# A change to a kernel

A Trainium2 kernel in raw Bass. Each change is traced through the code before it is run; then its result is given, and at the end why.

## The inputs

The reference program's inputs, by name, type and shape:

~~~text
x: float32 [32, 128, 256]
ctx_1024: float32 [32, 128, 256]
mask_BxS2_ik0: int32 [32, 128]
g_xattn: float32 [2]
g_ffn: float32 [2]
L0_xattn_W_Q: float32 [256, 256]
L0_xattn_b_Q: float32 [256]
L0_xattn_W_K: float32 [256, 256]
L0_xattn_b_K: float32 [256]
L0_xattn_W_V: float32 [256, 256]
L0_xattn_b_V: float32 [256]
L0_xattn_W_O: float32 [256, 256]
L0_xattn_b_O: float32 [256]
L0_ffn_router_w: float32 [256, 8]
L0_ffn_router_b: float32 [8]
L0_ffn_W1: float32 [8, 256, 1024]
L0_ffn_b1: float32 [8, 1024]
L0_ffn_W2: float32 [8, 1024, 256]
L0_ffn_b2: float32 [8, 256]
L1_xattn_Wq: float32 [256, 256]
L1_xattn_Wk: float32 [256, 256]
L1_xattn_Wv: float32 [256, 256]
L1_ffn_router_w: float32 [8, 256]
L1_ffn_w_gate: float32 [8, 512, 256]
L1_ffn_w_up: float32 [8, 512, 256]
L1_ffn_w_down: float32 [8, 256, 512]
~~~

## The kernel

This version passes the check below. Parts that the changes do not touch are left out, as marked.

~~~python
from contextlib import ExitStack
import numpy as np
import concourse.bass as bass
from concourse import mybir
F32 = mybir.dt.float32
F32R = mybir.dt.float32r
I32 = mybir.dt.int32
U32 = mybir.dt.uint32
ACT = mybir.ActivationFunctionType
ALU = mybir.AluOpType
AX = mybir.AxisListType
B, S, D, NH, DK = 32, 128, 256, 16, 16
T = B * S
E = 8
F0, F1 = 1024, 512
G = 4
# ... lines 17 to 24 stand in the diff
W0N = 2 * F0 + 8 * D + 8
W1N = 2 * 2 * F1 + 4 * D
# ... lines 27 to 35 left out
C_ID, C_UT, C_ONE, C_CAUS = 0, 128, 256, 384
C_IOTA = 512
# ... lines 38 to 44 stand in the diff
    c = np.zeros((128, NC_), np.float32)
    p = np.arange(128)
    c[:, C_ID:C_ID + 128] = np.eye(128)
    c[:, C_UT:C_UT + 128] = p[:, None] < p[None, :]
    c[:, C_ONE:C_ONE + 128] = 1.0
    c[:, C_CAUS:C_CAUS + 128] = np.where(p[None, :] > p[:, None], NEG_R, 0.0)
# ... lines 51 to 57 stand in the diff
    c[:, C_PAD + D] = 4 * T
    return c
class Mark:
# ... lines 61 to 66 left out
    def __call__(self, *key):
        assert self.keys[self.n] == key, (self.sem.name, key, self.keys[self.n])
# ... lines 69 to 73 left out
    def up(self):
        self.n += 1
        return self.sem, 1
# ... lines 77 to 82 left out
    def wait_ge(self, sem, n):
        if n > self.been.get(sem.name, 0):
            self.eng.wait_ge(sem, n)
            self.been[sem.name] = n
# ... lines 87 to 90 left out
        self.g, self.lo, self.hi, self.n, self.key = g, lo, hi, hi - lo, (g, lo)
# ... lines 92 to 121 left out
def step(s, name):
    for b in range(B):
# ... lines 124 to 129 stand in the diff
def program(nc, A):
    ctx = ExitStack()
    with ctx:
        def sb(name, shape, dt=F32):
            return ctx.enter_context(nc.sbuf_tensor(name, shape, dt))
        def mark(name, keys, step=1):
            return Mark(ctx.enter_context(nc.semaphore(name)), keys, step)
        def chain(name):
            return Chain(ctx.enter_context(nc.semaphore(name)))
        xs_d = [nc.dram_tensor(n, (E * REG, m), F32, kind="Internal").ap() for n, m in zip(("xs_scr", "xs1_scr"), ROWS)]
        ys_d = [nc.dram_tensor("ys_scr", (2 * T, D), F32, kind="Internal").ap(), A["out"].rearrange("b s d -> (b s) d")]
        cst = sb("cst", [128, NC_])
        X = sb("X", [128, B, D])
        KXR = sb("KXR", [128, 2 * 4096], F32R)
# ... lines 144 to 146 left out
        WR = sb("WR", [128, 4, 2, 2, D], F32R)
        QR = sb("QR", [128, 2, 2, 2, 512], F32R)
# ... lines 149 to 162 left out
        xi = sb("xi", [128, 4, 2], I32)
        xg = sb("xg", [128, 4, 2])
        su = sb("su", [128, NT - KE])
        b1s = sb("b1s", [128, 2, 8])
# ... lines 167 to 182 left out
        PF = sb("PF", [128, 2, G])
        PI = sb("PI", [128, 2, 2, G], I32)
# ... lines 185 to 192 stand in the diff
        tvi = sb("tvi", [128, 2, NT], I32)
        ta = sb("ta", [128, 4, E])
        pdi = sb("pdi", [128, E], I32)
        KX = KXR[:, :].rearrange("p (r z m h k) -> p r z m h k", r=2, z=2, m=2, h=8)
        KXF = KXR[:, :].bitcast(F32).rearrange("p (r n) -> p r n", r=2)
        XS = [QR[:, r, :, 0, :] for r in range(2)]
        WH = KXR[:, 0:4096]
        WL = KXR[:, 4096:8192]
# ... lines 201 to 206 left out
        KT = U1[:, 0:4096].bitcast(F32R).rearrange("p (r b z m k) -> p r b z m k", r=2, b=G, z=2, m=2)
# ... lines 208 to 216 left out
        HB = U3[:, 0:4096].rearrange("p (r f n) -> p r f n", r=2, f=8)
        YL = U4[:, 0:6 * D].rearrange("p (r k d) -> p r k d", r=3, k=2)
        ON = U4[:, 6 * D:8 * D].rearrange("p (r d) -> p r d", r=2)
        xt = U4[:, 0:4 * ROW].rearrange("p (r a d) -> p r a d", r=2, a=2)
        yo = U4[:, 4 * ROW:4 * ROW + 4 * D].rearrange("p (r a d) -> p r a d", r=2, a=2)
        PS = [ctx.enter_context(nc.psum_tensor(f"ps{i}", [128, 512], F32)) for i in range(8)]
        SB_, PTB, OB, BK, BO_, HBK, YB = PS[0:3], PS[3:5], PS[5], PS[6], PS[7], (PS[2], PS[0], PS[1], PS[3]), PS[4:6]
        ident = cst[:, C_ID:C_ID + 128]
        oview = A["out"].rearrange("b s d -> s b d")
        xin = A["x"].rearrange("b s d -> s b d")
        def xr(g):
            return XR if g < NG - 1 else XR2
        def hs(i, z, f0, f1):
            if i % 2 == 0:
                v = PTR[:, z * 2048:(z + 1) * 2048]
            elif z == 0 or f1 <= 4:
                v = WRf[:, z * 2048:(z + 1) * 2048]
            else:
                v, f0, f1 = MKf, f0 - 4, f1 - 4
            return v[:, f0 * TS:f1 * TS].rearrange("p (f n) -> p f n", n=TS)
        LL = range(2)
        units = [(L, i) for L in LL for i in range(NU)]
        bats = [(L, b) for L in LL for b in range(B)]
        gt2 = [(L, g, t) for L in LL for g in range(NG) for t in range(2)]
        grps = [(L, g) for L in LL for g in range(NG)]
        prts = [(L,) + p.key for L in LL for p in PARTS]
        prt2 = [k + (t,) for k in prts for t in range(2)]
        tiles = [(L, i) for L in LL for i in range(NT)]
# ... lines 245 to 250 stand in the diff
        d_ctx = [mark(f"d_ctx{r}", [k for k in grps if k[1] % 2 == r], 16) for r in range(2)]
        d_mi = mark("d_mi", range(NG), 16)
        d_k = [mark(f"d_k{r}", [(L, b, h) for L, b in bats if key_queue(L, b) == r for h in range(8)], 16) for r in range(3)]
        d_yl = [mark(f"d_yl{r}", [b for b in range(B) if b % 3 == r], 16) for r in range(3)]
        d_out = mark("d_out", range(NG), 16)
        d_sc = [mark(f"d_sc{r}", [(L,) + p.key + (z, j) for L in LL for p in PARTS if p.g % 2 == r for z in range(2) for j in range(p.lo, p.hi)], 16) for r in range(2)]
        d_fw = [mark(f"d_fw{n}", tiles, 16) for n in range(4)]
# ... lines 258 to 264 stand in the diff
        s_kz = mark("s_kz", [(L, r) for L in LL for r in range(2)])
        s_wq = mark("s_wq", LL)
        WORDER = ((1, 0, 2, 3), (1, 0, 2))
        s_wh = mark("s_wh", [(L, i) for L in LL for i in WORDER[L]])
        s_wl = mark("s_wl", [(L, i) for L in LL for i in WORDER[L]])
# ... lines 270 to 285 left out
        v_yl = mark("v_yl", range(B))
        v_rs2, a_xr, p_tok, v_lg, v_sel, v_ga1, a_gx, v_ga, v_rk, v_pi = (
            mark(n, prts) for n in ("v_rs2", "a_xr", "p_tok", "v_lg", "v_sel", "v_ga1", "a_gx", "v_ga", "v_rk", "v_pi"))
        v_xr = mark("v_xr", prts)
# ... lines 290 to 300 stand in the diff
        v_c, p_c = chain("v_c"), chain("p_c")
        def w_cols(L, wb, n):
            nf, o2 = NFs[L], (2 * F0, 4 * F1)[L]
# ... lines 304 to 306 left out
            half = nf * D // 2
# ... lines 308 to 347 left out
        before, place = {}, {}
        for L in LL:
# ... lines 350 to 374 left out
                w.wait_ge(*before[use])
        def ct_low(L, g):
# ... lines 377 to 387 stand in the diff
            e.matmul(o, wh, xl, start=False, stop=False)
            return e.matmul(o, wl, xh, start=False, stop=done)
        def pe_proj(e, L, bank, wi, src, m):
# ... lines 391 to 394 left out
        def pe_turn(e, w, L, g, t):
            w.wait_ge(*v_ln1[L, g])
            w.wait_ge(*d_cst[0])
            bank = place[L, "xt", g, t]
# ... lines 399 to 401 left out
        def pe_query(e, w, L, g, m):
            w.wait_ge(*s_wl[L, 0])
            w.wait_ge(*v_xt[L, g, 1])
            pe_proj(e, L, place[L, "q", g, m], 0, XT, m).then_inc(*m_q(L, g, m))
        def pe_key(e, w, L, g, m):
            w.wait_ge(*s_wl[L, 1])
            w.wait_ge(*ct_low(L, g))
            pe_proj(e, L, place[L, "k", g, m], 1, CT, m).then_inc(*m_k(L, g, m))
# ... lines 410 to 448 left out
        def pe_step(e, w, L, s):
            if 0 <= s < NU:
                i, bank = s, pt_place["p", s]
# ... lines 452 to 456 left out
            if 0 <= s + 4 < NU:
                i = s + 4
                b, m, z = i // 4, (i // 2) % 2, i % 2
                g, j, bank = b // G, b % G, SB_[i % 3]
# ... lines 461 to 474 left out
            if (b := bat(s, 6)) is not None:
                bank = pt_place["o", b]
# ... lines 477 to 505 left out
            for p in PARTS:
# ... lines 507 to 522 left out
                if s == p.rk:
# ... lines 524 to 527 left out
                    e.matmul(place[L, "rk", p.key][:, 32:32 + p.n * E], cst[:, C_ONE:C_ONE + 128], sv, start=True, stop=True).then_inc(*m_rk(*k))
# ... lines 529 to 537 left out
                        pe_turn_x(e, w, L, i)
        def pe_turn_x(e, w, L, i):
# ... lines 540 to 562 stand in the diff
            w.wait_ge(*v_h[L, i, f if L else f // 2])
            w.wait_ge(*l_w[2 + 2 * f // nf][L, i])
            high, low = (hs(i, z, f, f + 1)[:, 0, a * 128:a * 128 + 128] for z in range(2))
            return three(e, YB[a][:, 0:D], (high, low), (WH[:, c:c + D], WL[:, c:c + D]), f == 0, f == nf - 1)
# ... lines 567 to 586 stand in the diff
        def pe_experts(e, w, L):
            for q in range(4):
                pe_up(e, w, L, 0, q)
                pe_late(e, w, L, 0, q)
            for i in range(1, NT):
# ... lines 592 to 595 left out
                    if q % 2:
                        pe_late(e, w, L, i, q // 2)
# ... lines 598 to 604 stand in the diff
                w.wait_ge(*s_wq[L])
            e.activation(WR[:, i, 0], WS[:, i], ACT.Copy).then_inc(*s_wh(L, i))
        def act_context(e, w, L, g):
# ... lines 608 to 610 left out
            e.activation(CT[:, 0], CX[:, g % 2], ACT.Copy).then_inc(*a_ct(L, g))
        def act_turn(e, w, L, g, t):
# ... lines 613 to 615 left out
            e.activation(XT[:, 0, t], place[L, "xt", g, t][:, :], ACT.Copy).then_inc(*a_xt(L, g, t))
        def act_query(e, w, L, g, m):
# ... lines 618 to 620 left out
            bank = place[L, "q", g, m]
# ... lines 622 to 646 left out
        def keys(e, w, L, b):
# ... lines 648 to 652 left out
            for h in range(8):
                hs = slice(16 * h, 16 * h + 16)
# ... lines 655 to 679 left out
        def act_step(e, w, L, s):
# ... lines 681 to 710 left out
            for p in PARTS:
                k, g, js = (L,) + p.key, p.g, p.js
                for t in range(2):
                    if s == p.alt[t]:
# ... lines 715 to 718 left out
                        e.activation(LT[:, t, cs], place[L, "lt", p.key, t][:, cs], ACT.Copy).then_inc(*a_lt(*k, t))
                if s == p.axr:
# ... lines 721 to 723 left out
                    e.activation(xr(g)[:, 1, js, 0:D], xr(g)[:, 0, js, 0:D], ACT.Copy).then_inc(*a_xr(*k))
# ... lines 725 to 741 left out
        def pad(e, w, L, x):
            w.wait_ge(*v_pd[L])
            v = e.value_load(pdi[0:1, x:x + 1], min_val=0, max_val=E * REG - TS)
            e.dma_start(xs_d[L][bass.ds(v, TS), :].rearrange("(a p) d -> p a d", a=2),
                        cst[:, C_PAD:C_PAD + ROWS[L]][:, None, :].to_broadcast([128, 2, ROWS[L]])).then_inc(*d_pad[x](L))
        def act_w(e, w, L, i, n):
            w.wait_ge(*d_fw[n][L, i])
            if i:
                w.wait_ge(*(m_h[L, i - 1, 2 * n + 1] if n < 2 else m_dn[L, i - 1, n - 2]))
            e.activation(w_cols(L, WH, n), w_raw(L, n), ACT.Copy).then_inc(*a_w[n](L, i))
        def act_turn_x(e, w, L, i):
# ... lines 753 to 770 stand in the diff
            elif i or q == 3:
                w.wait_ge(*m_av[L, NU - 1])
            if L == 0:
# ... lines 774 to 792 stand in the diff
                act_step(e, w, L, s)
        def act_experts(e, w, L):
            for i in range(NT):
                if L == 1 and i >= 2:
# ... lines 797 to 803 stand in the diff
                    if L == 0:
                        act_hidden_high(e, w, 0, i, q)
                    elif q:
                        act_hidden_high(e, w, 1, i, q - 1)
# ... lines 808 to 825 left out
            if L == 0:
                w.wait_ge(*m_dn[0, NT - 2, 1])
# ... lines 828 to 832 left out
        def dve_rsqrt_start(e, w, r, js):
# ... lines 834 to 837 left out
            e.tensor_scalar(rsi[:, r, 0, js], v.bitcast(I32), 1, None, ALU.arith_shift_right).then_inc(*v_c.up())
# ... lines 839 to 867 left out
            e.tensor_tensor(XT[:, 1, t], place[L, "xt", g, t][:, :], XT[:, 0, t].bitcast(F32), ALU.subtract).then_inc(*v_xt(L, g, t))
        def dve_query(e, w, L, g, m):
            w.wait_ge(*a_q[L, g, m])
            hi, lo, bank = QR[:, g % 2, 0, m].bitcast(F32), QR[:, g % 2, 1, m], place[L, "q", g, m]
# ... lines 872 to 876 left out
        def dve_key(e, w, L, g, m):
            w.wait_ge(*a_k[L, g, m])
            bank4 = place[L, "k", g, m][:, :].rearrange("p (b k) -> p b k", b=G)
            hi, lo = KT[:, g % 2, :, 0, m].bitcast(F32), KT[:, g % 2, :, 1, m]
# ... lines 881 to 1077 left out
        def dve_step(e, w, L, s):
# ... lines 1079 to 1116 left out
            if L == 0 and s == 2:
                w.wait_ge(*s_bomm[0])
                e.tensor_tensor(bo[:, :], bo[:, :], place[0, "bo", 0][:, 0:D], ALU.add).then_inc(*v_c.up())
                w.wait_ge(*v_c.now)
                w.wait_ge(*s_th[0])
                e.tensor_scalar(bo[:, :], bo[:, :], th[:, 0:1], None, ALU.mult).then_inc(*s_bov(0))
# ... lines 1123 to 1151 left out
                if s == p.rows:
                    dve_rows(e, w, L, p)
# ... lines 1154 to 1160 stand in the diff
                w.wait_ge(*v_xup[L, b])
                e.bn_stats(st6[:, 1, b % G], X[:, b]).then_inc(*v_c.up())
# ... lines 1163 to 1175 left out
        def dve_lists_early(e, w, L, n):
            c, ti = CR[:, GE * G], cst[:, C_TILE:C_TILE + KE]
            lt = cst[:, C_LT:C_LT + 64].rearrange("p (a b) -> p a b", a=E)
            ge = tge[:, 0:KE]
            if n == 0:
                w.wait_ge(*v_c.now)
                e.tensor_scalar(tli[:, 0], c, 0.0, None, ALU.add).then_inc(*v_c.up())
                w.wait_ge(*v_c.now)
                e.tensor_scalar(tli[:, 1], tli[:, 0], 8, None, ALU.arith_shift_right).then_inc(*v_c.up())
                w.wait_ge(*v_c.now)
                e.tensor_copy(tl[:, 0], tli[:, 1]).then_inc(*v_c.up())
                w.wait_ge(*v_c.now)
                e.tensor_tensor(tlm[:, :, :], tl[:, 0:1, :].to_broadcast([128, E, E]), lt, ALU.mult).then_inc(*v_c.up())
            elif n == 1:
                w.wait_ge(*v_c.now)
                e.tensor_reduce(tl[:, 1], tlm[:, :, :], AX.X, ALU.add).then_inc(*v_c.up())
                e.tensor_scalar(tl[:, 2], tl[:, 0], float(-TS), float(REG), ALU.mult, ALU.add).then_inc(*v_c.up())
                w.wait_ge(*v_c.now)
                e.tensor_tensor(ge, ti[:, :, None].to_broadcast([128, KE, E]), tl[:, 1:2, :].to_broadcast([128, KE, E]), ALU.is_ge).then_inc(*v_c.up())
                e.tensor_scalar(ta[:, 0], tl[:, 1], float(KE), None, ALU.min).then_inc(*v_c.up())
                e.memset(ta[:, 2], 0.0).then_inc(*v_c.up())
            elif n == 2:
                w.wait_ge(*v_c.now)
                e.tensor_reduce(tv[:, 1, 0:KE], ge, AX.X, ALU.add).then_inc(*v_c.up())
                e.tensor_copy(ta[:, 1], ta[:, 0]).then_inc(*v_c.up())
                w.wait_ge(*v_c.now)
                e.tensor_tensor(ge, ge, tl[:, 2:3, :].to_broadcast([128, KE, E]), ALU.mult).then_inc(*v_c.up())
                e.tensor_tensor(ta[:, 1, 1:E], ta[:, 0, 1:E], ta[:, 0, 0:E - 1], ALU.subtract).then_inc(*v_c.up())
                w.wait_ge(*v_c.now)
                e.tensor_reduce(tv[:, 2, 0:KE], ge, AX.X, ALU.add).then_inc(*v_c.up())
                e.tensor_tensor(ta[:, 2, 0:E - 1], ta[:, 1, 1:E], ta[:, 1, 0:E - 1], ALU.subtract).then_inc(*v_c.up())
            else:
                w.wait_ge(*v_c.now)
                e.scalar_tensor_tensor(tv[:, 3, 0:KE], ti, float(TS), tv[:, 2, 0:KE], ALU.mult, ALU.add).then_inc(*v_c.up())
                e.tensor_scalar(ta[:, 3], ta[:, 2], float(TS), float(REG), ALU.mult, ALU.add).then_inc(*v_c.up())
                e.tensor_copy(tvi[:, 0, 0:KE], tv[:, 1, 0:KE]).then_inc(*v_c.up())
# ... lines 1212 to 1257 stand in the diff
                w.wait_ge(*m_s[L, NU - 1])
            hi = w_cols(L, WH, n).bitcast(F32)
# ... lines 1260 to 1301 stand in the diff
        def dve_experts(e, w, L):
            for i in range(NT):
                if L == 0 and i >= 2:
# ... lines 1305 to 1311 stand in the diff
                            dve_hidden(e, w, 1, i, q - 1)
                    else:
                        dve_hidden(e, w, 0, i, q)
# ... lines 1315 to 1336 left out
        def pool_context(e, w, L, g):
            w.wait_ge(*a_ct[L, g])
            e.tensor_tensor(CT[:, 1], CX[:, g % 2], CT[:, 0].bitcast(F32), ALU.subtract).then_inc(*p_ct(L, g))
# ... lines 1340 to 1358 left out
        def pool_step(e, w, L, s):
# ... lines 1360 to 1365 left out
            if L == 0 and (b := bat(s, 6)) is not None:
                w.wait_ge(*s_bov[0])
                w.wait_ge(*v_ln1[0, b // G])
                e.tensor_tensor(X[:, b], X[:, b], bo[:, :], ALU.add).then_inc(*p_xb(b))
            for p in PARTS:
# ... lines 1371 to 1382 left out
                for n, (z, j) in enumerate((z, j) for z in range(2) for j in range(p.lo, p.hi)):
                    if s == p.scatter[n]:
# ... lines 1385 to 1387 left out
                        e.indirect_dma_start(xs_d[L], bass.IndirectOffsetOnAxis(ap=PI[:, g % 2, z, j:j + 1], axis=0),
                                             xr(g)[:, z, j, 0:ROWS[L]], None).then_inc(*d_sc[g % 2](L, g, p.lo, z, j))
# ... lines 1390 to 1397 left out
                pool_step(e, w, L, s)
        def pool_y(e, w, L, i):
# ... lines 1400 to 1409 stand in the diff
                    ins = e.indirect_dma_start(ys_d[0], at, yo[:, r, a, :], None, bounds_check=2 * T - 1, oob_is_err=False)
                else:
                    ins = e.indirect_dma_start(ys_d[1], at, yo[:, r, a, :], None, bounds_check=T - 1, oob_is_err=False, compute_op=ALU.add)
                ins.then_inc(*d_fy[r](L, i, a))
        def pool_experts(e, w, L):
# ... lines 1415 to 1425 left out
            low_w(e, w, L, NT - 1, 3)
            for i in (NT - 2, NT - 1):
# ... lines 1428 to 1434 stand in the diff
            src = A[("wpack0", "wpack1")[L]][bass.ds(v, 1)].rearrange("e p n -> p (e n)")
# ... lines 1436 to 1442 stand in the diff
            w.wait_ge(*(v_tl[L] if i >= KE else v_tl0[L]))
            if i == 0:
                for g in (GE - 2, GE - 1):
                    w.wait_ge(*d_sc[g % 2][L, g, 0, 1, G - 1])
                if L == 1:
                    w.wait_ge(*v_yl[B - 1])
# ... lines 1449 to 1451 left out
            if i == KE:
                for x in range(E):
# ... lines 1454 to 1464 stand in the diff
        def sp_load_x(e, g):
            e.dma_start(X[:, g * G:(g + 1) * G, :], xin[:, g * G:(g + 1) * G, :]).then_inc(*d_x[g](g))
# ... lines 1467 to 1479 left out
        def sp_first(e, w, L):
            if L == 0:
# ... lines 1482 to 1487 left out
                e.dma_start(cst[:, :], A["consts"]).then_inc(*d_cst(0))
# ... lines 1489 to 1639 left out
~~~

## The check

Each version is built for the chip and then run in the instruction-level simulator with its race detector on. The run must end, and the outputs must be finite and agree with the reference within bounds. A version can fail by a data race, a semaphore race, a deadlock, NaN or inf, wrong values, a read of memory that it has not written, or a refusal by the build. The simulator fills memory that was never written with NaN and refuses most reads of bytes that still belong to an earlier tile.

## Change 1, to the kernel above

~~~diff
--- before.py
+++ after.py
@@ -17,8 +17,10 @@
 NG = B // G
 TS = 256
 REG = T + TS
-NT = (2 * T - E) // TS + E
+NT, NPAIR = 40, 31
 GE, KE = 6, 16
+SINGLES = (2, 5, 7)
+HALF = TS // 2
 assert KE <= -(-(2 * GE * G * S - E * (TS - 1)) // TS)
 ROW = D + 2
 ROWS = (D + 1, D + 2)
@@ -38,7 +40,7 @@
 C_REG = C_IOTA + 32
 C_LT = C_REG + 32
 C_TILE = C_LT + 64
-C_TOK = C_TILE + NT - KE
+C_TOK = C_TILE + max(KE, NPAIR - KE)
 C_PAD = C_TOK + 2 * B
 NC_ = C_PAD + ROW
 def constants():
@@ -51,7 +53,7 @@
     c[:, C_IOTA:C_IOTA + 32] = np.tile(np.arange(E), G)
     c[:, C_REG:C_REG + 32] = np.tile(np.arange(E) * REG, G)
     c[:, C_LT:C_LT + 64] = (np.arange(E)[None, :] <= np.arange(E)[:, None]).reshape(-1)
-    c[:, C_TILE:C_TILE + NT - KE] = np.arange(NT - KE)
+    c[:, C_TILE:C_TOK] = np.arange(C_TOK - C_TILE)
     for k in range(2):
         for b in range(B):
             c[:, C_TOK + k * B + b] = k * T + b * S + p
@@ -124,6 +126,17 @@
         if s == (START + LATE_AT[name][b] if b in LATE_AT[name] else 4 * b + AT[name]):
             return b
     return None
+def single(i):
+    return i >= KE and (i - KE) % 8 in SINGLES
+def halves(i):
+    return range(1 if single(i) else 2)
+def column(i):
+    if i < KE:
+        return i
+    n = sum(single(m) for m in range(i))
+    return NPAIR + n if single(i) else i - n
+assert sum(not single(i) for i in range(NT)) == NPAIR and single(NT - 1)
+assert 2 * NPAIR + NT - NPAIR == 2 * T // HALF + E - 1
 def late(i, k):
     s = START + 4 * i + k
     return s if s < LAST else None
@@ -185,8 +198,8 @@
         GA = sb("GA", [128, 2, 2, B])
         GT = sb("GT", [128, 2, B])
         CR = sb("CR", [128, B + 1, E])
-        tl = sb("tl", [128, 4, E])
-        tli = sb("tli", [128, 2, E], I32)
+        tl = sb("tl", [128, 9, E])
+        tli = sb("tli", [128, 3, E], I32)
         tlm = sb("tlm", [128, E, E])
         tge = sb("tge", [128, NT - KE, E])
         tv = sb("tv", [128, 4, NT - KE])
@@ -245,6 +258,7 @@
         NFs = (8, 4)
         hid = [(L, i, q) for L in LL for i in range(NT) for q in range(4)]
         tile2 = [(L, i, a) for L in LL for i in range(NT) for a in range(2)]
+        rows2 = [(L, i, a) for L in LL for i in range(NT) for a in halves(i)]
         d_ws = [mark(f"d_ws{n}", [0], 16) for n in range(4)]
         d_bq, d_cst, d_small = mark("d_bq", [0], 16), mark("d_cst", [0], 16), mark("d_small", range(5), 16)
         d_x = [mark(f"d_x{g}", [g], 16) for g in range(NG)]
@@ -258,7 +272,7 @@
         d_b1 = [mark(f"d_b1{r}", [i for i in range(NT) if i % 2 == r], 16) for r in range(2)]
         d_fx = [mark(f"d_fx{r}", [k for k in tiles if k[1] % 2 == r], 16) for r in range(2)]
         d_b2 = [mark(f"d_b2{r}", [i for i in range(NT) if i % 2 == r], 16) for r in range(2)]
-        d_fy = [mark(f"d_fy{r}", [k for k in tile2 if k[1] % 2 == r], 16) for r in range(2)]
+        d_fy = [mark(f"d_fy{r}", [k for k in rows2 if k[1] % 2 == r], 16) for r in range(2)]
         d_pad = [mark(f"d_pad{x}", LL, 16) for x in range(E)]
         d_w2 = mark("d_w2", range(3), 16)
         s_th, s_bq, s_ir, s_va = (mark(n, [0]) for n in ("s_th", "s_bq", "s_ir", "s_va"))
@@ -290,11 +304,14 @@
         a_lt = mark("a_lt", prt2)
         v_pd, v_tl0, v_tl = mark("v_pd", LL), mark("v_tl0", LL), mark("v_tl", LL)
         m_x, a_x, v_x, v_xi = (mark(n, tiles) for n in ("m_x", "a_x", "v_x", "v_xi"))
-        m_h, a_h, a_hh, v_h = mark("m_h", hid), mark("a_h", hid), mark("a_hh", hid), mark("v_h", hid)
+        m_h, a_h, a_hh, v_h = mark("m_h", hid), mark("a_h", [k for k in hid if k[0] or not single(k[1])]), mark("a_hh", hid), mark("v_h", hid)
+        a_t, v_s = (mark(n, [k for k in hid if single(k[1])]) for n in ("a_t", "v_s"))
         v_hm = mark("v_hm", [k[1:] for k in hid if k[0] == 1])
-        m_dn, v_y = mark("m_dn", tile2), mark("v_y", [k for k in tile2 if k[0] == 0])
-        a_y = mark("a_y", [k for k in tile2 if k[0] == 1])
+        m_dn, v_y = mark("m_dn", tile2), mark("v_y", [k for k in rows2 if k[0] == 0])
+        a_y = mark("a_y", [k for k in rows2 if k[0] == 1])
         m_y = (v_y, a_y)
+        def end(i):
+            return halves(i)[-1]
         a_w = [mark(f"a_w{n}", tiles) for n in range(4)]
         v_w1, v_w2, p_w0, p_w3 = (mark(n, tiles) for n in ("v_w1", "v_w2", "p_w0", "p_w3"))
         l_w = (p_w0, v_w1, v_w2, p_w3)
@@ -377,11 +394,11 @@
             return (p_ct if g else v_ct)[L, g]
         def experts_out(w, L):
             w.wait_ge(*m_dn[L, NT - 1, 1])
-            w.wait_ge(*m_y[L][L, NT - 1, 1])
+            w.wait_ge(*m_y[L][L, NT - 1, end(NT - 1)])
             w.wait_ge(*v_h[L, NT - 1, 3])
             w.wait_ge(*p_w3[L, NT - 1])
-            w.wait_ge(*d_fy[(NT - 1) % 2][L, NT - 1, 1])
-            w.wait_ge(*d_fy[NT % 2][L, NT - 2, 1])
+            w.wait_ge(*d_fy[(NT - 1) % 2][L, NT - 1, end(NT - 1)])
+            w.wait_ge(*d_fy[NT % 2][L, NT - 2, end(NT - 2)])
         def three(e, o, left, right, first, done):
             (wh, wl), (xh, xl) = left, right
             e.matmul(o, wh, xh, start=first, stop=False)
@@ -540,23 +557,30 @@
             bank = place[L, "tx", i]
             w.wait_ge(*d_fx[i % 2][L, i])
             bank_free(w, L, "tx", i)
+            n = len(halves(i))
             for t in range(2):
-                for a in range(2):
-                    ins = e.transpose(bank[:, t * 256 + a * 128:t * 256 + (a + 1) * 128], xt[:, i % 2, a, t * 128:(t + 1) * 128], ident)
+                for a in halves(i):
+                    c = (t * n + a) * 128
+                    ins = e.transpose(bank[:, c:c + 128], xt[:, i % 2, a, t * 128:(t + 1) * 128], ident)
             ins.then_inc(*m_x(L, i))
         def pe_up(e, w, L, i, q):
             w.wait_ge(*v_x[L, i])
             w.wait_ge(*l_w[q // 2][L, i])
             if i:
-                w.wait_ge(*(v_h[1, i - 1, q] if L else a_h[0, i - 1, q]))
+                w.wait_ge(*(v_h[1, i - 1, q] if L else v_s[0, i - 1, q] if single(i - 1) else a_h[0, i - 1, q]))
             else:
                 w.wait_ge(*(a_p[L, NU - 3], a_p[L, NU - 2], a_p[L, NU - 1], a_pt[L, NU - 1])[q])
             for z in range(2):
                 f = q if L else 2 * q + z
                 for t in range(2):
                     c = t * (F0, F1)[L] + f * 128 + z * L * 2 * F1
-                    ins = three(e, HBK[q][:, z * 256:z * 256 + 256], (WH[:, c:c + 128], WL[:, c:c + 128]),
-                                (XS[i % 2][:, 0, t * 256:t * 256 + 256], XS[i % 2][:, 1, t * 256:t * 256 + 256]), t == 0, t == 1)
+                    if single(i):
+                        o, xx = HBK[q][:, z * 256:z * 256 + 256], XS[i % 2][:, :, t * 128:t * 128 + 128]
+                        e.matmul(o, WH[:, c:c + 128], xx, start=t == 0, stop=False)
+                        ins = e.matmul(o, WL[:, c:c + 128], xx, start=False, stop=t == 1)
+                    else:
+                        ins = three(e, HBK[q][:, z * 256:z * 256 + 256], (WH[:, c:c + 128], WL[:, c:c + 128]),
+                                    (XS[i % 2][:, 0, t * 256:t * 256 + 256], XS[i % 2][:, 1, t * 256:t * 256 + 256]), t == 0, t == 1)
             ins.then_inc(*m_h(L, i, q))
         def pe_rows(e, w, L, i, f, a):
             nf, c = NFs[L], (2 * F0, 4 * F1)[L] + f * D
@@ -567,20 +591,14 @@
         def pe_down(e, w, L, i, half):
             nf = NFs[L]
             if i:
-                w.wait_ge(*m_y[L][L, i - 1, 1])
+                w.wait_ge(*m_y[L][L, i - 1, end(i - 1)])
             else:
                 w.wait_ge(*v_on[L, B - 1])
                 w.wait_ge(*a_o[L, B - 1])
             for f in range(half * nf // 2, (half + 1) * nf // 2):
-                for a in range(2):
+                for a in halves(i):
                     ins = pe_rows(e, w, L, i, f, a)
             ins.then_inc(*m_dn(L, i, half))
-        def pe_down_last(e, w, L):
-            w.wait_ge(*m_y[L][L, NT - 2, 1])
-            for a in range(2):
-                for f in range(NFs[L]):
-                    ins = pe_rows(e, w, L, NT - 1, f, a)
-                ins.then_inc(*m_dn(L, NT - 1, a))
         def pe_late(e, w, L, i, k):
             if (s := late(i, k)) is not None:
                 pe_step(e, w, L, s)
@@ -598,7 +616,8 @@
                 for half in range(2):
                     pe_down(e, w, L, i - 1, half)
                     pe_late(e, w, L, i, 2 + half)
-            pe_down_last(e, w, L)
+            for half in range(2):
+                pe_down(e, w, L, NT - 1, half)
         def act_weight(e, w, L, i):
             w.wait_ge(*(d_w2[2] if L else d_ws[i][0]))
             if i == 0:
@@ -753,18 +772,19 @@
             w.wait_ge(*m_x[L, i])
             if i >= 2:
                 w.wait_ge(*m_h[L, i - 2, 3])
-            e.activation(XS[i % 2][:, 0], place[L, "tx", i][:, :], ACT.Copy).then_inc(*a_x(L, i))
+            n = 256 * len(halves(i))
+            e.activation(XS[i % 2][:, 0, 0:n], place[L, "tx", i][:, 0:n], ACT.Copy).then_inc(*a_x(L, i))
         def act_y(e, w, i):
             w.wait_ge(*v_xi[1, i])
             if i >= 2:
-                w.wait_ge(*d_fy[i % 2][1, i - 2, 1])
+                w.wait_ge(*d_fy[i % 2][1, i - 2, end(i - 2)])
             else:
                 w.wait_ge(*v_xup[1, B - 1])
-            for a in range(2):
-                w.wait_ge(*m_dn[1, i, a if i == NT - 1 else 1])
+            w.wait_ge(*m_dn[1, i, 1])
+            for a in halves(i):
                 e.activation(yo[:, i % 2, a], YB[a][:, 0:D], ACT.Copy, scale=xg[:, i % 4, a:a + 1]).then_inc(*a_y(1, i, a))
         def act_hidden(e, w, L, i, q):
-            r = i % 2
+            r, n = i % 2, 128 * len(halves(i))
             w.wait_ge(*m_h[L, i, q])
             if i >= 2:
                 w.wait_ge(*v_h[L, i - 2, q])
@@ -774,19 +794,34 @@
                 w.wait_ge(*d_b1[r][i])
                 for z in range(2):
                     f = 2 * q + z
-                    ins = e.activation(HB[:, r, f], HBK[q][:, z * 256:z * 256 + 256], ACT.Relu, bias=b1s[:, r, f:f + 1])
+                    ins = e.activation(HB[:, r, f, 0:n], HBK[q][:, z * 256:z * 256 + n], ACT.Relu, bias=b1s[:, r, f:f + 1])
                 ins.then_inc(*a_h(0, i, q))
             else:
-                e.activation(HB[:, r, q], HBK[q][:, 0:256], ACT.Silu).then_inc(*a_h(1, i, q))
+                e.activation(HB[:, r, q, 0:n], HBK[q][:, 0:n], ACT.Silu).then_inc(*a_h(1, i, q))
+        def act_part(e, w, L, i, q):
+            r, part = i % 2, HBK[q][:, :].rearrange("p (z n) -> p z n", z=2)[:, :, HALF:TS]
+            w.wait_ge(*m_h[L, i, q])
+            w.wait_ge(*v_h[L, i - 2, q])
+            if L == 0:
+                w.wait_ge(*d_b1[r][i])
+                for z in range(2):
+                    f = 2 * q + z
+                    ins = e.activation(HB[:, r, f, HALF:TS], part[:, z], ACT.Identity, bias=b1s[:, r, f:f + 1])
+            else:
+                ins = e.activation(HB[:, r, 4 + q].rearrange("p (z n) -> p z n", z=2), part, ACT.Copy)
+            ins.then_inc(*a_t(L, i, q))
+        def act_gate(e, w, i, q):
+            w.wait_ge(*v_s[1, i, q])
+            e.activation(HB[:, i % 2, 4 + q, 0:HALF], HB[:, i % 2, q, 0:HALF], ACT.Silu).then_inc(*a_h(1, i, q))
         def act_hidden_high(e, w, L, i, q):
-            r = i % 2
-            w.wait_ge(*(v_hm[i, q] if L else a_h[0, i, q]))
+            r, n = i % 2, 128 * len(halves(i))
+            w.wait_ge(*(v_hm[i, q] if L else v_s[0, i, q] if single(i) else a_h[0, i, q]))
             if i >= 2:
                 w.wait_ge(*m_dn[L, i - 2, 1])
             if L == 0:
-                ins = e.activation(hs(i, 0, 2 * q, 2 * q + 2), HB[:, r, 2 * q:2 * q + 2], ACT.Copy)
-            else:
-                ins = e.activation(hs(i, 0, q, q + 1)[:, 0], HBK[q][:, 256:512], ACT.Copy)
+                ins = e.activation(hs(i, 0, 2 * q, 2 * q + 2)[:, :, 0:n], HB[:, r, 2 * q:2 * q + 2, 0:n], ACT.Relu if single(i) else ACT.Copy)
+            else:
+                ins = e.activation(hs(i, 0, q, q + 1)[:, 0, 0:n], HBK[q][:, 256:256 + n], ACT.Copy)
             ins.then_inc(*a_hh(L, i, q))
         def act_late(e, w, L, i, k):
             if (s := late(i, k)) is not None:
@@ -797,7 +832,24 @@
                     act_y(e, w, i - 2)
                 if i:
                     act_w(e, w, L, i - 1, 3)
-                for q in range(4):
+                for q in range(4 if single(i) else 0):
+                    act_part(e, w, L, i, q)
+                    if q == 0 and i + 1 < NT:
+                        act_turn_x(e, w, L, i + 1)
+                    if q == 1 and i + 1 < NT:
+                        act_w(e, w, L, i + 1, 0)
+                    if L == 0 and q:
+                        act_hidden_high(e, w, 0, i, q - 1)
+                    if L == 1 and q:
+                        act_gate(e, w, i, q - 1)
+                    if L == 1 and q > 1:
+                        act_hidden_high(e, w, 1, i, q - 2)
+                if single(i) and L == 0:
+                    act_hidden_high(e, w, 0, i, 3)
+                elif single(i):
+                    act_gate(e, w, i, 3)
+                    act_hidden_high(e, w, 1, i, 2)
+                for q in range(0 if single(i) else 4):
                     act_hidden(e, w, L, i, q)
                     if q == 1 and i + 1 < NT:
                         act_w(e, w, L, i + 1, 0)
@@ -1154,7 +1206,7 @@
             for n in range(4):
                 if s == LIST0 + n:
                     dve_lists_early(e, w, L, n)
-            for n in range(3):
+            for n in range(4):
                 if s == LIST1 + n:
                     dve_lists(e, w, L, n)
             if (b := step(s, "stats")) is not None:
@@ -1212,46 +1264,76 @@
                 w.wait_ge(*v_c.now)
                 e.tensor_copy(tvi[:, 1, 0:KE], tv[:, 3, 0:KE]).then_inc(*v_tl0(L))
         def dve_lists(e, w, L, part):
-            n, lt, ti = CR[:, B], cst[:, C_LT:C_LT + 64].rearrange("p (a b) -> p a b", a=E), cst[:, C_TILE:C_TILE + NT - KE]
+            n, lt, ti = CR[:, B], cst[:, C_LT:C_LT + 64].rearrange("p (a b) -> p a b", a=E), cst[:, C_TILE:C_TOK]
+            np_, nl = NPAIR - KE, NT - KE
+            pairs, ends, cuts, sums, over, rest, du, dp, ds = (tl[:, m] for m in range(9))
             if part == 0:
                 w.wait_ge(*v_c.now)
-                e.tensor_tensor(tl[:, 3], CR[:, B], cst[:, C_REG:C_REG + E], ALU.add).then_inc(*v_c.up())
-                e.tensor_scalar(tli[:, 0], n, float(TS - 1), None, ALU.add).then_inc(*v_c.up())
-                w.wait_ge(*v_c.now)
-                e.tensor_copy(pdi[:, :], tl[:, 3]).then_inc(*v_pd(L))
+                e.tensor_tensor(sums, CR[:, B], cst[:, C_REG:C_REG + E], ALU.add).then_inc(*v_c.up())
+                e.tensor_scalar(tli[:, 0], n, float(HALF - 1), None, ALU.add).then_inc(*v_c.up())
+                w.wait_ge(*v_c.now)
+                e.tensor_copy(pdi[:, :], sums).then_inc(*v_pd(L))
                 e.tensor_scalar(tli[:, 1], tli[:, 0], 8, None, ALU.arith_shift_right).then_inc(*v_c.up())
-                w.wait_ge(*v_c.now)
-                e.tensor_copy(tl[:, 2], tli[:, 1]).then_inc(*v_c.up())
-                w.wait_ge(*v_c.now)
-                e.tensor_tensor(tl[:, 0], tl[:, 2], ta[:, 1], ALU.subtract).then_inc(*v_c.up())
+                e.tensor_scalar(tli[:, 2], tli[:, 0], 7, None, ALU.arith_shift_right).then_inc(*v_c.up())
+                w.wait_ge(*v_c.now)
+                e.tensor_copy(pairs, tli[:, 1]).then_inc(*v_c.up())
+                e.tensor_copy(rest, tli[:, 2]).then_inc(*v_c.up())
+                w.wait_ge(*v_c.now)
+                e.tensor_tensor(pairs, pairs, ta[:, 1], ALU.subtract).then_inc(*v_c.up())
                 w.wait_ge(*v_c.now)
                 e.tensor_tensor(tlm[:, :, :], tl[:, 0:1, :].to_broadcast([128, E, E]), lt, ALU.mult).then_inc(*v_c.up())
-                e.scalar_tensor_tensor(tl[:, 3], tl[:, 0], float(-TS), ta[:, 3], ALU.mult, ALU.add).then_inc(*v_c.up())
-                w.wait_ge(*v_c.now)
-                e.tensor_reduce(tl[:, 1], tlm[:, :, :], AX.X, ALU.add).then_inc(*v_c.up())
-                w.wait_ge(*v_c.now)
-                e.tensor_scalar(tl[:, 2], tl[:, 1], -1.0, None, ALU.add).then_inc(*v_c.up())
+                w.wait_ge(*v_c.now)
+                e.tensor_reduce(ends, tlm[:, :, :], AX.X, ALU.add).then_inc(*v_c.up())
+                w.wait_ge(*v_c.now)
+                e.tensor_scalar(ends, ends, float(np_), None, ALU.min).then_inc(*v_c.up())
+                w.wait_ge(*v_c.now)
+                e.tensor_copy(cuts, ends).then_inc(*v_c.up())
+                w.wait_ge(*v_c.now)
+                e.tensor_tensor(tl[:, 2, 1:E], tl[:, 1, 1:E], tl[:, 1, 0:E - 1], ALU.subtract).then_inc(*v_c.up())
+                e.memset(du, 0.0).then_inc(*v_c.up())
             elif part == 1:
                 w.wait_ge(*v_c.now)
-                e.tensor_scalar(tv[:, 0], ti, tl[:, 2, E - 1:E], None, ALU.min).then_inc(*v_c.up())
-                w.wait_ge(*v_c.now)
-                e.tensor_tensor(tge[:, :, :], tv[:, 0, :, None].to_broadcast([128, NT - KE, E]),
-                                tl[:, 1:2, :].to_broadcast([128, NT - KE, E]), ALU.is_ge).then_inc(*v_c.up())
+                e.tensor_tensor(over, cuts, ta[:, 1], ALU.add).then_inc(*v_c.up())
+                e.scalar_tensor_tensor(dp, cuts, float(-TS), ta[:, 3], ALU.mult, ALU.add).then_inc(*v_c.up())
+                w.wait_ge(*v_c.now)
+                e.scalar_tensor_tensor(rest, over, -2.0, rest, ALU.mult, ALU.add).then_inc(*v_c.up())
+                e.tensor_tensor(tl[:, 6, 0:E - 1], tl[:, 4, 1:E], tl[:, 4, 0:E - 1], ALU.subtract).then_inc(*v_c.up())
+                w.wait_ge(*v_c.now)
+                e.tensor_tensor(tlm[:, :, :], tl[:, 5:6, :].to_broadcast([128, E, E]), lt, ALU.mult).then_inc(*v_c.up())
+                e.tensor_scalar(du, du, float(TS), float(REG), ALU.mult, ALU.add).then_inc(*v_c.up())
+                w.wait_ge(*v_c.now)
+                e.tensor_reduce(sums, tlm[:, :, :], AX.X, ALU.add).then_inc(*v_c.up())
+                e.scalar_tensor_tensor(ds, rest, float(-HALF), du, ALU.mult, ALU.add).then_inc(*v_c.up())
+                w.wait_ge(*v_c.now)
+                e.tensor_scalar(pairs, ends, -1.0, None, ALU.add).then_inc(*v_c.up())
+                e.tensor_scalar(cuts, sums, -1.0, None, ALU.add).then_inc(*v_c.up())
+                e.tensor_scalar(over, over, 2.0, None, ALU.mult).then_inc(*v_c.up())
+                w.wait_ge(*v_c.now)
+                e.tensor_scalar(tv[:, 0, 0:np_], ti[:, 0:np_], tl[:, 0, E - 1:E], None, ALU.min).then_inc(*v_c.up())
+                e.tensor_scalar(tv[:, 0, np_:nl], ti[:, 0:nl - np_], tl[:, 2, E - 1:E], None, ALU.min).then_inc(*v_c.up())
+            elif part == 2:
+                w.wait_ge(*v_c.now)
+                for lo, hi, m in ((0, np_, 1), (np_, nl, 3)):
+                    e.tensor_tensor(tge[:, lo:hi], tv[:, 0, lo:hi, None].to_broadcast([128, hi - lo, E]),
+                                    tl[:, m:m + 1, :].to_broadcast([128, hi - lo, E]), ALU.is_ge).then_inc(*v_c.up())
                 w.wait_ge(*v_c.now)
                 e.tensor_reduce(tv[:, 1], tge[:, :, :], AX.X, ALU.add).then_inc(*v_c.up())
                 w.wait_ge(*v_c.now)
-                e.tensor_tensor(tge[:, :, :], tge[:, :, :], tl[:, 3:4, :].to_broadcast([128, NT - KE, E]), ALU.mult).then_inc(*v_c.up())
+                for lo, hi, m in ((0, np_, 7), (np_, nl, 8)):
+                    e.tensor_tensor(tge[:, lo:hi], tge[:, lo:hi], tl[:, m:m + 1, :].to_broadcast([128, hi - lo, E]), ALU.mult).then_inc(*v_c.up())
                 w.wait_ge(*v_c.now)
                 e.tensor_reduce(tv[:, 2], tge[:, :, :], AX.X, ALU.add).then_inc(*v_c.up())
             else:
                 w.wait_ge(*v_c.now)
-                e.tensor_scalar(tv[:, 3], tv[:, 0], ta[:, 1, 0:1], float(TS), ALU.add, ALU.mult).then_inc(*v_c.up())
-                e.tensor_scalar(su[:, :], ti, tl[:, 2, E - 1:E], float(4 * T), ALU.is_gt, ALU.mult).then_inc(*v_c.up())
+                e.tensor_scalar(tv[:, 3, 0:np_], tv[:, 0, 0:np_], ta[:, 1, 0:1], float(TS), ALU.add, ALU.mult).then_inc(*v_c.up())
+                e.tensor_scalar(tv[:, 3, np_:nl], tv[:, 0, np_:nl], tl[:, 4, 0:1], float(HALF), ALU.add, ALU.mult).then_inc(*v_c.up())
+                e.tensor_scalar(su[:, 0:np_], ti[:, 0:np_], tl[:, 0, E - 1:E], float(4 * T), ALU.is_gt, ALU.mult).then_inc(*v_c.up())
+                e.tensor_scalar(su[:, np_:nl], ti[:, 0:nl - np_], tl[:, 2, E - 1:E], float(4 * T), ALU.is_gt, ALU.mult).then_inc(*v_c.up())
                 e.tensor_copy(tvi[:, 0, KE:NT], tv[:, 1]).then_inc(*v_c.up())
                 w.wait_ge(*v_c.now)
                 e.tensor_tensor(tv[:, 3], tv[:, 3], tv[:, 2], ALU.add).then_inc(*v_c.up())
                 w.wait_ge(*v_c.now)
-                e.tensor_copy(tvi[:, 1, KE:NT], tv[:, 3]).then_inc(*v_tl(L))
+                e.tensor_scalar(tvi[:, 1, KE:NT], tv[:, 3], 0.0, None, ALU.max).then_inc(*v_tl(L))
         def low_w(e, w, L, i, n):
             w.wait_ge(*a_w[n][L, i])
             if i == 0:
@@ -1260,42 +1342,62 @@
             e.tensor_tensor(w_cols(L, WL, n), w_raw(L, n), hi, ALU.subtract).then_inc(*l_w[n](L, i))
         def dve_turn_x(e, w, L, i):
             w.wait_ge(*a_x[L, i])
-            e.tensor_tensor(XS[i % 2][:, 1], place[L, "tx", i][:, :], XS[i % 2][:, 0].bitcast(F32), ALU.subtract).then_inc(*v_x(L, i))
+            m, n = len(halves(i)), 256 * len(halves(i))
+            e.tensor_tensor(XS[i % 2][:, 1, 0:n], place[L, "tx", i][:, 0:n], XS[i % 2][:, 0, 0:n].bitcast(F32), ALU.subtract).then_inc(*v_x(L, i))
             if i >= 4:
-                w.wait_ge(*d_fy[i % 2][L, i - 4, 1])
+                w.wait_ge(*d_fy[i % 2][L, i - 4, end(i - 4)])
                 if L == 1:
-                    w.wait_ge(*a_y[L, i - 4, 1])
+                    w.wait_ge(*a_y[L, i - 4, end(i - 4)])
             if L == 1:
-                e.tensor_copy(xg[:, i % 4], xt[:, i % 2, :, D + 1]).then_inc(*v_c.up())
+                e.tensor_copy(xg[:, i % 4, 0:m], xt[:, i % 2, 0:m, D + 1]).then_inc(*v_c.up())
             if i < KE or L == 0:
-                ins = e.tensor_copy(xi[:, i % 4], xt[:, i % 2, :, D])
+                ins = e.tensor_copy(xi[:, i % 4, 0:m], xt[:, i % 2, 0:m, D])
             else:
                 if i == KE:
                     w.wait_ge(*v_tl[L])
-                ins = e.tensor_scalar(xi[:, i % 4], xt[:, i % 2, :, D], su[:, i - KE:i - KE + 1], None, ALU.add)
+                c = column(i) - KE
+                ins = e.tensor_scalar(xi[:, i % 4, 0:m], xt[:, i % 2, 0:m, D], su[:, c:c + 1], None, ALU.add)
             ins.then_inc(*v_xi(L, i))
         def dve_y(e, w, i):
             w.wait_ge(*d_b2[i % 2][i])
             if i >= 2:
-                w.wait_ge(*d_fy[i % 2][0, i - 2, 1])
+                w.wait_ge(*d_fy[i % 2][0, i - 2, end(i - 2)])
             else:
                 w.wait_ge(*m_ot[B - 1])
-            for a in range(2):
-                w.wait_ge(*m_dn[0, i, a if i == NT - 1 else 1])
+            w.wait_ge(*m_dn[0, i, 1])
+            for a in halves(i):
                 e.tensor_tensor(yo[:, i % 2, a], YB[a][:, 0:D], b2s[:, i % 2], ALU.add).then_inc(*v_y(0, i, a))
         def dve_hidden(e, w, L, i, q):
+            n = 128 * len(halves(i))
             w.wait_ge(*a_hh[L, i, q])
             if L == 0:
-                high, low = (hs(i, z, 2 * q, 2 * q + 2) for z in range(2))
-                ins = e.tensor_tensor(low, HB[:, i % 2, 2 * q:2 * q + 2], high.bitcast(F32), ALU.subtract)
-            else:
-                high, low = (hs(i, z, q, q + 1)[:, 0] for z in range(2))
-                ins = e.tensor_tensor(low, HBK[q][:, 256:512], high.bitcast(F32), ALU.subtract)
+                high, low = (hs(i, z, 2 * q, 2 * q + 2)[:, :, 0:n] for z in range(2))
+                if single(i):
+                    ins = e.scalar_tensor_tensor(low, HB[:, i % 2, 2 * q:2 * q + 2, 0:n], 0.0, high.bitcast(F32), ALU.max, ALU.subtract)
+                else:
+                    ins = e.tensor_tensor(low, HB[:, i % 2, 2 * q:2 * q + 2], high.bitcast(F32), ALU.subtract)
+            else:
+                high, low = (hs(i, z, q, q + 1)[:, 0, 0:n] for z in range(2))
+                ins = e.tensor_tensor(low, HBK[q][:, 256:256 + n], high.bitcast(F32), ALU.subtract)
             ins.then_inc(*v_h(L, i, q))
+        def dve_sum(e, w, L, i, q):
+            r, part = i % 2, HBK[q][:, :].rearrange("p (z n) -> p z n", z=2)[:, :, 0:HALF]
+            w.wait_ge(*a_t[L, i, q])
+            if L == 0:
+                hb = HB[:, r, 2 * q:2 * q + 2]
+                ins = e.tensor_tensor(hb[:, :, 0:HALF], part, hb[:, :, HALF:TS], ALU.add)
+            else:
+                o, t = (HB[:, r, f].rearrange("p (z n) -> p z n", z=2) for f in (q, 4 + q))
+                ins = e.tensor_tensor(o, part, t, ALU.add)
+            ins.then_inc(*v_s(L, i, q))
         def dve_gated(e, w, i, q):
             w.wait_ge(*a_h[1, i, q])
-            up = HBK[q][:, 256:512]
-            e.tensor_tensor(up, HB[:, i % 2, q], up, ALU.mult).then_inc(*v_hm(i, q))
+            r, up = i % 2, HBK[q][:, 256:256 + 128 * len(halves(i))]
+            if single(i):
+                left, right = HB[:, r, 4 + q, 0:HALF], HB[:, r, q, HALF:TS]
+            else:
+                left, right = HB[:, r, q], up
+            e.tensor_tensor(up, left, right, ALU.mult).then_inc(*v_hm(i, q))
         def dve_late(e, w, L, i, k):
             if (s := late(i, k)) is not None:
                 dve_step(e, w, L, s)
@@ -1305,7 +1407,22 @@
                     dve_y(e, w, i - 2)
                 if L == 0 and i == NT - 4:
                     dve_scale_query_weight(e, w, 1)
-                for q in range(4):
+                for q in range(4 if single(i) else 0):
+                    dve_sum(e, w, L, i, q)
+                    if q == 0 and i + 1 < NT:
+                        dve_turn_x(e, w, L, i + 1)
+                    if L == 0 and q:
+                        dve_hidden(e, w, 0, i, q - 1)
+                    if L == 1 and q:
+                        dve_gated(e, w, i, q - 1)
+                    if L == 1 and q > 1:
+                        dve_hidden(e, w, 1, i, q - 2)
+                if single(i) and L == 0:
+                    dve_hidden(e, w, 0, i, 3)
+                elif single(i):
+                    dve_gated(e, w, i, 3)
+                    dve_hidden(e, w, 1, i, 2)
+                for q in range(0 if single(i) else 4):
                     if L == 1:
                         dve_gated(e, w, i, q)
                         if q:
@@ -1400,10 +1517,10 @@
             r = i % 2
             w.wait_ge(*v_xi[L, i])
             if i:
-                w.wait_ge(*d_fy[1 - r][L, i - 1, 1])
+                w.wait_ge(*d_fy[1 - r][L, i - 1, end(i - 1)])
             elif L == 1:
                 w.wait_ge(*d_out[NG - 1])
-            for a in range(2):
+            for a in halves(i):
                 w.wait_ge(*m_y[L][L, i, a])
                 at = bass.IndirectOffsetOnAxis(ap=xi[:, i % 4, a:a + 1], axis=0)
                 if L == 0:
@@ -1428,7 +1545,8 @@
                 pool_y(e, w, L, i)
         def sp_expert(e, w, L, i):
             w.wait_ge(*(v_tl[L] if i >= KE else v_tl0[L]))
-            return e.value_load(tvi[0:1, 0, i:i + 1], min_val=0, max_val=E - 1)
+            c = column(i)
+            return e.value_load(tvi[0:1, 0, c:c + 1], min_val=0, max_val=E - 1)
         def sp_fetch(e, w, L, i, n, v):
             if i:
                 w.wait_ge(*l_w[n][L, i - 1])
@@ -1436,7 +1554,7 @@
             e.dma_start(w_raw(L, n), w_cols(L, src, n)).then_inc(*d_fw[n](L, i))
         def sp_fetch_b1(e, w, i, v):
             if i >= 2:
-                w.wait_ge(*a_h[0, i - 2, 3])
+                w.wait_ge(*(a_t if single(i - 2) else a_h)[0, i - 2, 3])
             e.dma_start(b1s[:, i % 2], A["wpack0"][bass.ds(v, 1)].rearrange("e p n -> p (e n)")[:, 2 * F0 + 8 * D:W0N]).then_inc(*d_b1[i % 2](i))
         def sp_fetch_x(e, w, L, i):
             r = i % 2
@@ -1454,11 +1572,12 @@
                     w.wait_ge(*d_pad[x][L])
                 for g in (NG - 2, NG - 1):
                     w.wait_ge(*d_sc[g % 2][L, g, 0, 1, G - 1])
-            v = e.value_load(tvi[0:1, 1, i:i + 1], min_val=0, max_val=E * REG - TS)
-            e.dma_start(xt[:, r, :, 0:ROWS[L]], xs_d[L][bass.ds(v, TS), :].rearrange("(a p) d -> p a d", a=2)).then_inc(*d_fx[r](L, i))
+            c, m = column(i), len(halves(i))
+            v = e.value_load(tvi[0:1, 1, c:c + 1], min_val=0, max_val=E * REG - m * HALF)
+            e.dma_start(xt[:, r, 0:m, 0:ROWS[L]], xs_d[L][bass.ds(v, m * HALF), :].rearrange("(a p) d -> p a d", a=m)).then_inc(*d_fx[r](L, i))
         def sp_fetch_b2(e, w, i, v):
             if i >= 2:
-                w.wait_ge(*v_y[0, i - 2, 1])
+                w.wait_ge(*v_y[0, i - 2, end(i - 2)])
             else:
                 w.wait_ge(*m_xt[0, NG - 1, 1])
             e.dma_start(b2s[:, i % 2], A["L0_ffn_b2"][bass.ds(v, 1)].rearrange("e n -> (e n)").partition_broadcast(128)).then_inc(*d_b2[i % 2](i))
~~~

### Trace

1. The hunks in order.
 - Constants: NT 39 becomes 40, NPAIR=31, SINGLES, HALF=128; C_TILE width becomes 16.
 - `single`, `halves`, `column`: tile kind and list column.
 - `tl` 9 rows, `tli` 3 rows; `su`, `tge`, `tv`, `tvi` follow NT.
 - Marks: `rows2`, `d_fy`, `a_h` without layer-0 singles, new `a_t`, `v_s`, `v_y`/`a_y` on `rows2`, `end`.
 - `experts_out`: waits use `end`.
 - PE: transposes to 256 columns, `pe_up` with a two-plane moving operand, `pe_down` over `halves`; `pe_down_last` removed.
 - ACT: `act_turn_x`, `act_y`, `act_hidden`, `act_part`, `act_gate`, `act_hidden_high`, loop for singles.
 - DVE: lists in four parts, `dve_turn_x`, `dve_y`, `dve_hidden`, `dve_sum`, `dve_gated`, loop for singles.
 - Pool and SP: `pool_y`, `sp_expert`, `sp_fetch_b1`, `sp_fetch_x`, `sp_fetch_b2`.

2. Counts. Singles from 16 with (i-16)%8 in (2,5,7) are 18, 21, 23, 26, 29, 31, 34, 37, 39: nine. Pairs are 31. 62+9=71 and 8192/128+7=71, so both asserts hold. `column(17)=17`, `column(18)=31`, `column(38)=38-8=30`, `column(39)=39`. Late columns are 15 pairs and 9 singles, 24 in all, equal to NT-KE. `ti` has 16 entries, enough for KE=16, 15 and 9.

3. Lists, part 0. `(n+127)>>8` is the number of whole pairs of 128-row halves and `>>7` the number of halves. The cumulative pairs are cut by `ALU.min` at 15, and `cuts` is their difference, written after a wait on the copy. `du` is cleared before part 1. Each dependent stage has `w.wait_ge(*v_c.now)`.

4. Lists, parts 1 to 3. `rest = halves - 2*over`; a single's start is `(t + 2*over[0])*128` plus the sum of `REG + 256*(over[j+1]-over[j]) - 128*rest[j]`, which telescopes to `e*REG + 256*over[e] + 128*(t-before)`. Can zero singles give a bad index? `tv[:,0]` is then -1 and the start can be -128; `ALU.max` with 0.0 closes that, and `su` marks the tile in layer 1. In layer 0 such a tile only rewrites equal rows, and its pad rows are skipped. `over` is doubled only after `du` has used it. `LIST1` and `LAST` are left out, so whether step LIST1+3 runs in time cannot be formed.

5. `pe_up` for a single. `XS[i % 2][:, :, t*128:t*128+128]` is [128,2,128], 256 columns; `o` gets w·xh in columns 0:128 and w·xl in 128:256, from WH then WL. `start` is true only at t=0 with WH. Group z=1 opens after z=0 has closed, in disjoint columns, so clearing the bits, as the Trainium skill's PSUM page describes for `first_mm`, harms nothing. XS columns 0:256 come from `act_turn_x` and `dve_turn_x`, and the transpose columns `(t*n+a)*128` match.

6. Single hidden path, layer 0, i=18, q=0. ACT copies the upper 128 columns of both z with bias into HB, `a_t`; DVE adds the lower columns, `v_s`; ACT applies Relu into `hs`, `a_hh`; DVE writes the low part with max and subtract, `v_h`. ACT and DVE touch bank HBK[0] in sequence because `dve_sum` has `w.wait_ge(*a_t[L, i, q])`. `pe_up(19,0)` waits for `v_s[0,18,0]`, after both reads. One PSUM operand per vector instruction: legal.

7. Layer 1, i=21. ACT: part0, turn, part1, w, gate0, part2, gate1, high0, part3, gate2, high1, gate3, high2. DVE: sum0, turn, sum1, gated0, sum2, gated1, hid0, sum3, gated2, hid1, gated3, hid2. high0 needs only `v_hm` of gated0 and PE's `m_dn[1, 19, 1]`, which comes before tile 21's `m_h`, and part3 follows high0, so no cycle. HB reuse by i=23 is closed by `w.wait_ge(*v_h[L, i - 2, q])`. The q=3 remainder lies in left-out lines.

8. Output. After single 18, tile 19 waits `m_y[..,18,0]`; bank YB[1] was last read by tile 17, earlier in the same mark. `pool_y` emits one scatter for a single and waits `d_fy[1-r][L,i-1,end(i-1)]`. `dve_turn_x` waits on i-4 with `end`. All counts agree with `rows2`. For NT=40, `d_fy[NT % 2][L, NT - 2, ...]` is parity 0 with tile 38: right.

9. The parity of NT changed, so unchanged lines naming NT need testing. `hs` chooses by `if i % 2 == 0: v = PTR...`, else `WRf` and `MKf`. Before, the last tile was 38 (PTR) and NT-2=37 was the last user of WRf. Now the last tile is 39 (WRf and MKf), and NT-2=38 uses PTR. 

10. The printed, unchanged ACT lines are `if L == 0:` / `w.wait_ge(*m_dn[0, NT - 2, 1])`, behind layer 0's experts. Formerly that meant all PE reads of WRf were over. What does ACT write into that memory next? `act_weight` does `e.activation(WR[:, i, 0], WS[:, i], ACT.Copy)`, and layer 1 begins with weight 1 (`WORDER[1]`=(1,0,2)). WR is 4×2×2×256=4096 columns per partition, the extent `hs` uses of WRf. WR[:,1,0] is columns 1024:1536, which is f=4,5 of the high part of tile 39 at 256 columns each.

11. Does another printed wait order them? `act_weight(1, .)` waits `d_w2[2]` and, for i==0, `s_wq[1]`; `dve_scale_query_weight(e, w, 1)` runs at i == NT-4. Neither follows tile 39. PE reads tile 39's high part in `pe_down(39)`, which is issued after `m_dn[0,38,1]` and after `m_y[0][0,38,1]`. DVE's `dve_hidden(39)` also reads and writes WRf. So the wait passes before PE has read f=4,5 of tile 39. Lines 828 to 832 are left out; `experts_out` there would cover it, but would make the printed wait on NT-2 pointless.

12. Remaining places. `sp_fetch_b1` waits `a_t` for a single i-2, after the bias reads. `sp_fetch_x` loads 128 rows into `xt[:, r, 0:1]`, and `v` is bounded by E*REG-128. `pe_down(39, half)` waits `v_h` and `l_w` in `pe_rows`. Space grows by about 0.2 KiB per partition.

13. Weighing. The single-tile arithmetic, its bank handovers and counts close. The fault found is the stale parity assumption: layer 1's weight split on ACT overwrites WR while PE and DVE still use it as tile 39's hidden store, with nothing printed to order them. With the race detector on, this is met before the values are compared. The doubts that remain are the five unseen lines and the unseen list step. The forecast is a data race at the end of layer 0's experts.

Verdict before the run: it fails with a data race (chance of passing: 17 in 100).

### Result

The version failed with a data race.

~~~text
RaceCondition: Single-core race (core 0)
WRITE(WR) without proper synchronization with prior op READ(WR) which is DVE instruction #1270, but this WRITE is only synchronized with DVE instructions through #1269.
Prior Instruction I-18940 : DVE TensorScalarPtr wait:S[a_hh]>=159 out=[dt.float32r@MK_set:[[1024, 128], [256, 2], [1, 128]]] in=[dt.float32@U3_set+3072:[[4096, 128], [256, 2], [1, 128]], 0, dt.float32@WR_set+1024:[[4096, 128], [256, 2], [1, 128]]] op0=AluOpType.max reverse0=False op1=AluOpType.subtract reverse1=False apply_transpose=False is_tensor_scalar_addr=False is_scalar_tensor_tensor=True is_tensor_tensor_scan=False negate_second_output=False  update:S[v_h]++1
Current Instruction I-13542 : ACT Activation wait:S[d_w2]>=48 out=[dt.float32r@WR_set+1024:[[4096, 128], [1, 512]]] in=[dt.float32@XR_set+512:[[2064, 128], [1, 512]], 0, 1, 0] func=ActivationFunctionType.Copy  update:S[s_wh]++1
~~~

## Trying a fix

Steps 10 and 11 found this: `act_weight(1, 1)` writes `WR_set+1024`, which DVE #1270, `dve_hidden` of tile 39, q=2 (`a_hh` >= 159 = 39*4+3), still reads. The write must wait for `m_dn[0, NT - 1, 1]`, which follows DVE's and PE's reads; placing it in `act_weight` covers every layer-1 weight.

~~~diff
--- before.py
+++ after.py
@@ -620,4 +620,6 @@
                 pe_down(e, w, L, NT - 1, half)
         def act_weight(e, w, L, i):
+            if L:
+                w.wait_ge(*m_dn[0, NT - 1, 1])
             w.wait_ge(*(d_w2[2] if L else d_ws[i][0]))
             if i == 0:
~~~

`pe_down(39, 1)` follows the waits for `v_h[0, 39, 3]` and PE's reads of WR, so its mark orders ACT's rewrite after both engines. The risk is a deadlock if left-out code puts `act_w(0, 39, 3)` after the weights, or has DVE await `s_wh` before `dve_y(38)`; both orders look unlikely. A second fault, such as the list step LIST1+3 or a left-out wait tied to NT's parity, weighs more. Chance of passing: 68 in 100.

The patched version passed the check.

The run confirms that ordering layer 1's weight split behind `m_dn[0, NT - 1, 1]` removes the race and that the patched version, its left-out lines included, does not deadlock in the simulator; it was not run on a chip. The patch cures the fault. It gives up the overlap of that split with tile 39's down product. The wait on `m_dn[0, NT - 2, 1]` still names tile 38 and could be brought up to date.

## Why change 1 failed

A buffer may be rewritten only after its last reader, and for a tile's hidden store that reader is the tile's own down product. The rule comes from the code and the message. Before the change the last tile, 38, used `PTR`, so the wait on NT-2 named tile 37, the last user of `WRf`. The Trainium skill's overview page calls unsynchronised access to the same memory a real hazard, so the race is one on a chip too.

The trace in hindsight. The forecast was right. Steps 9 to 11 decided it, and what they rest on holds: the parity, the stale NT-2 guard and the overlap at `WR[:, 1, 0]` with tile 39. One detail of step 10 is false: `hs` does not use all 4096 columns of `WRf`. For z=1 that branch is taken only with `f1 <= 4`, so the columns it uses end at 3072, which leaves the overlap as it is. The message names the DVE read, which step 11 included beside the PE reads.

Step 11's doubt about left-out lines is settled: none ordered the pair. The doubt of step 4 about `LIST1` did not turn into a failure in the patched version's simulator run.

To carry over. When a tile count changes parity, check each buffer chosen by `i % 2` against every wait that names a tile counted from the end, such as `NT - 2`, as that buffer's last user.
